# A change to a kernel

A Trainium2 kernel in raw Bass. Each change is traced through the code before it is run; then its result is given, and at the end why.

## The inputs

From the reference program:

~~~python
kernel_name = 'mk_decoder_postln_d1_seqx_r2_14f615'
~~~

The reference program's inputs, by name, type and shape:

~~~text
x: float32 [16, 512, 512]
ctx_1024: float32 [16, 512, 512]
L0_attn_Wqkv: float32 [1536, 512]
L0_attn_bqkv: float32 [1536]
L0_attn_Wproj: float32 [512, 512]
L0_attn_bproj: float32 [512]
L0_attn_scale: float32 []
L0_xattn_wqg: float32 [512]
L0_xattn_bqg: float32 [512]
L0_xattn_wkg: float32 [512]
L0_xattn_bkg: float32 [512]
L0_xattn_wvg: float32 [512]
L0_xattn_bvg: float32 [512]
L0_xattn_wql: float32 [512]
L0_xattn_bql: float32 [512]
L0_xattn_wkl: float32 [512]
L0_xattn_bkl: float32 [512]
L0_xattn_wvl: float32 [512]
L0_xattn_bvl: float32 [512]
L0_xattn_wp: float32 [512]
L0_xattn_bp: float32 [512]
L0_ffn_Wr: float32 [512, 8]
L0_ffn_br: float32 [8]
L0_ffn_W1: float32 [8, 512, 2048]
L0_ffn_b1: float32 [8, 2048]
L0_ffn_W2: float32 [8, 2048, 512]
L0_ffn_b2: float32 [8, 512]
~~~

## The kernel

This version passes the check below. Parts that the changes do not touch are left out, as marked.

~~~python
import numpy as np
import concourse.bass as bass
from concourse import mybir
from contextlib import ExitStack
F32 = mybir.dt.float32
F32R = mybir.dt.float32r
U32 = mybir.dt.uint32
ALU = mybir.AluOpType
ACT = mybir.ActivationFunctionType
AX = mybir.AxisListType
P = 128
NB = 16
T = 512
C = 512
CC = C // P
TT = T // P
HD = 32
NH = C // HD
XH = 4
DFF = 2048
FC = DFF // P
NE = 8
SEG = P // TT
SUM = 32
EPS_DEN = 0.001
EPS_LN = 1e-05
XSCALE = float(C) ** -0.5
HALVES = 2 * FC
JOBS = 3 * CC
NQ = 3
NR = 2
NW = 4
NX = 3
EARLY = 6
LAST = FC - 4
def upto(batch, per, n):
    due = min(batch * per + n, NB * per)
    return due if due > 0 else None
def inside(b):
    return 0 <= b < NB
def plan(usual, *first):
    return np.array(list(first) + [usual] * (NB - len(first)))
def at(i, h, slot):
    return next((b for b in range(max(i - 3, 0), min(i + 2, NB)) if slot[b] == HALVES * (i - b) + h), None)
def step(i, h):
    for b in range(max(i - 3, 0), min(i + 2, NB)):
        n = HALVES * (i - b) + h - int(FFN[b])
        if 0 <= n < HALVES and n % 2 == 0:
            return FC * b + n // 2
    return None
JOB = [plan(*p) for p in ((0, 0, -12, -13), (1, 1, -11, -11), (2, 2, -5, -11), (4, 4, -3, -9), (5, 6, -1, -8), (6, 7, 0, -6), (10, 11, 2, 6), (11, 12, 4, 7), (12, 13, 4, 8), (14, 15, 5, 8), (15, 16, 8, 11), (16, 17, 9, 12))]
SPLIT_1 = plan(-1, 16)
LOAD_X = plan(17)
LOAD_CTXT = plan(18)
LOAD_XT = plan(20, 20, -2)
LOAD_CTX = plan(25, 23, 23)
DEN = plan(19, 17, 18)
RALL = plan(20, 18)
SPREAD = plan(21, 20)
HIGH = plan(22, 20, 21)
LOW = plan(23, 21)
PROJECT = plan(25, 23, 25, 26)
CTX_SUM = plan(26, 24, 26, 27)
SPLIT_X = plan(29, 27, 6, 30)
NORM_1 = plan(31, 30, 31, 32)
GRAM = plan(33)
SCORES = plan(34, 33)
CTX_ROW = plan(35, 33)
X_SUM = plan(36, 34)
EXPS = plan(39, 36)
WEIGH = plan(40, 37, 41)
TURN = plan(43, 41, 44)
CONST = plan(44, 43, 45)
ATTEND = plan(45, 43, 46)
NORM_2 = plan(51, 51, 52)
MEAN = plan(54, 53, 55)
ROUTE = plan(56, 54, 57)
CHOOSE = plan(57, 57, 56)
FFN = plan(64, 62)
def build(nc, d, out):
    wq_dram = nc.dram_tensor("wq_scratch", [JOBS, P, 2 * CC * P], F32, kind="Internal").ap()
    with ExitStack() as ctx:
        def sb(name, shape, dt=F32):
            return ctx.enter_context(nc.sbuf_tensor(name, shape, dt))
        def sem(name):
            return ctx.enter_context(nc.semaphore(name))
# ... lines 87 to 89 left out
        we_hi, we_lo = sb("we_hi", [P, NW, 2 * C], F32R), sb("we_lo", [P, NW, 2 * C], F32R)
# ... lines 91 to 93 left out
        xT_hi, xT_lo = sb("xT_hi", [P, CC, T], F32R), sb("xT_lo", [P, CC, T], F32R)
# ... lines 95 to 99 left out
        X = [sb(f"x{n}", [P, TT, C]) for n in range(NX)]
# ... lines 101 to 106 left out
        WKG, BKG, WKL, BKL, WVG, BVG, WVL, BVL = range(8)
# ... lines 108 to 117 left out
        WQG, BQG, WQL, BQL, WP, BP = range(6)
# ... lines 119 to 123 left out
        nbq, wp2 = sb("nbq", [P, 2, XH]), sb("wp2", [P, XH])
        c_col = sb("c_col", [P, XH])
        parts = sb("parts", [P, 2, XH])
        s_x, s_q = sb("s_x", [P, XH]), sb("s_q", [P, 2, XH])
        neg_max, neg_scaled, e_sum, e_rec, e_rec2, k_const = (
            sb(n, [P, 2, XH]) for n in ("neg_max", "neg_scaled", "e_sum", "e_rec", "e_rec2", "k_const"))
        k_all, k_all2 = sb("k_all", [P, XH]), sb("k_all2", [P, XH])
        by_expert, part_logits = sb("by_expert", [P, P]), sb("part_logits", [P, 1])
        logits, top, found = sb("logits", [1, NE]), sb("top", [1, NE]), sb("found", [1, NE], U32)
        idx = sb("idx", [1, NB], U32)
        b1 = sb("b1", [P, 2, FC])
        stats, mv = sb("stats", [P, 3, TT, 6]), sb("mv", [P, 3, TT, 2])
        var_e, rstd, neg_m, shift = (sb(n, [P, 3, TT]) for n in ("var_e", "rstd", "neg_m", "shift"))
        M0, M1, M2, H_PS = (ctx.enter_context(nc.psum_tensor(n, [P, 512], F32)) for n in ("m0", "m1", "m2", "h_ps"))
        acc = [ctx.enter_context(nc.psum_tensor(f"acc{t}", [P, C], F32)) for t in range(TT)]
        AB = [M0, M1]
        den_ps = M0[:, 0:P]
        by_head = M2[:, :].rearrange("p (h e) -> p h e", h=XH)
        col_ps = M2[:, 0:XH * SUM].rearrange("p (h e) -> p h e", h=XH)
        mean_ps, route_ps = M2[:, 0:P], M2[0:1, 0:NE]
        TR_BANK = [M2, M0, M1, M2]
        made, masks_done, preset, heads_mm = sem("made"), sem("masks_done"), sem("preset"), sem("heads_mm")
        small_in, consts_in = sem("small_in"), sem("consts_in")
        rq_in = [sem(f"rq_in{j}") for j in range(JOBS)]
        wp_in, wphi_done, wplo_done = sem("wp_in"), sem("wphi_done"), sem("wplo_done")
# ... lines 149 to 162 left out
        mv_done = [sem(f"mv{n}_done") for n in range(3)]
        ve_done = [sem(f"ve{n}_done") for n in range(3)]
        rstd_done = [sem(f"rstd{n}_done") for n in range(3)]
        nm_done = [sem(f"nm{n}_done") for n in range(3)]
        shift_done = [sem(f"shift{n}_done") for n in range(3)]
# ... lines 168 to 175 left out
        aT_mm, kb_mm, aT_done, kb_done, x1c_done = (sem(n) for n in ("aT_mm", "kb_mm", "aT_done", "kb_done", "x1c_done"))
        out_mm, res2_done = sem("out_mm"), sem("res2_done")
        xsum_done, x2sum_done = sem("xsum_done"), sem("x2sum_done")
        mean_mm, part_done, route_mm, logit_done, top_done, found_done, idx_done = (
            sem(n) for n in ("mean_mm", "part_done", "route_mm", "logit_done", "top_done", "found_done", "idx_done"))
        tr_mm, x2hi_done, x2lo_done = sem("tr_mm"), sem("x2hi_done"), sem("x2lo_done")
        we_in = [sem(f"we_in{s}") for s in range(NR)]
        b1_in = [sem("b1_in0"), sem("b1_in1")]
        whi_done, wlo_done = sem("whi_done"), sem("wlo_done")
        up_mm, h_done, hhi_done, hlo_done, down_mm, acc_mm = (
            sem(n) for n in ("up_mm", "h_done", "hhi_done", "hlo_done", "down_mm", "acc_mm"))
        b2_done, res3_done, stored = [sem("b2_done0"), sem("b2_done1")], sem("res3_done"), sem("stored")
        JOB_MM = (k_mm, v_mm, q_mm)
        x1_rest = a_v[:, :, :, :].rearrange("p v h e -> p v (h e)")
        def bank(a, j):
            return (acc if a == 1 or a == 2 and j < EARLY else AB)[j % 2]
        def out_bank(c, t):
            return (acc[2], acc[3], H_PS, M2)[t] if c == 0 else M2
        def row_bank(c):
            return H_PS[:, :].rearrange("p (h e) -> p h e", h=XH) if c == 0 else by_head
        def numer(a):
            return X[NX - 1] if a == 1 else y
        def qk(a):
            return raw[:, :, :].rearrange("p r (s n) -> p (r s) n", s=2) if a == 1 else xT_raw
        def y_hi(a):
            return x2T_hi if a == 1 else xT_hi
        def y_lo(a):
            return x2T_lo if a == 1 else xT_lo
        def context(c):
            return X[NX - 1] if c == 1 else ctx_tok
        def staged(j):
            return (raw_q, X[1], ctx_T)[j // 4][:, j % 4, :]
        def held(j):
            if j < NQ:
                return wq[:, j, :, :, :].rearrange("p s t n -> p (s t n)")
            if j < NQ + 2 * NW:
                return (we_hi, we_lo)[(j - NQ) // NW][:, (j - NQ) % NW, :]
            return h_hi[:, :, :].rearrange("p t n -> p (t n)")
        def up_bank(b, f):
            return (H_PS, M0, M1, M2)[f - LAST] if b == NB - 1 and f >= LAST else H_PS
        def h_part(usual, last, b, f):
            return last[:, f - LAST, :] if b == NB - 1 and f >= LAST else usual[:, f % 2, :]
        block = ctx.enter_context(nc.Block())
        MADE = 11
# ... lines 220 to 222 left out
        def _(sp):
            def load_raw(j):
                sp.dma_start(staged(j), d["w_qkv"][j]).then_inc(rq_in[j], 16)
            def store_job(j):
                sp.wait_ge(wqhi_done, j + 1)
                sp.wait_ge(wqlo_done, j + 1)
                sp.dma_start(wq_dram[j], held(j).bitcast(F32)).then_inc(wq_st[j % NQ], 16)
            def load_job(a, j):
                if (due := upto(a, CC, j // 3) if j >= NQ else upto(a - 1, CC, CC)) is not None:
                    sp.wait_ge(JOB_MM[j % NQ], due)
                if a == 2:
                    sp.wait_ge(wq_st[j % NQ], 16 * CC)
                sp.dma_start(wq[:, j % NQ, :, :, :].rearrange("p s t n -> p (s t n)").bitcast(F32), wq_dram[j]).then_inc(wq_in[j % NQ], 16)
# ... lines 236 to 245 left out
            sp.dma_start(x1_rest, d["xT"][1, :, 2:4, :]).then_inc(xT1_in, 16)
            sp.dma_start(X[NX - 1][:, :, :].rearrange("p t n -> p (t n)"), d["w_proj"]).then_inc(wp_in, 16)
            sp.dma_start(X[0][:, :, :], d["x_tok"][0]).then_inc(xtok_in, 16)
            sp.dma_start(rows[:, :, :], d["rows"].broadcast_to([P, 8, C])).then_inc(consts_in, 16)
            sp.dma_start(wr[:, :], d["wr"]).then_inc(consts_in, 16)
            sp.dma_start(br[:, :], d["br"]).then_inc(consts_in, 16)
            for i in range(NB + 3):
                for h in range(HALVES):
# ... lines 254 to 256 left out
                                store_job(j)
                            if a > 1 and j + NQ < JOBS:
                                load_job(a, j + NQ)
                            if a > 0 and inside(a + 1) and j + NQ >= JOBS:
                                load_job(a + 1, j + NQ - JOBS)
                    if (z := at(i, h, FFN + 45)) is not None:
                        if z < NB - 1:
                            sp.wait_ge(norm_done, TT * z + TT)
                            sp.dma_start(out[z], X[z % NX][:, :, :]).then_inc(stored, 16)
                        else:
                            for t in range(TT):
                                sp.wait_ge(norm_done, TT * z + t + 1)
                                sp.dma_start(out[z, :, t, :], X[z % NX][:, t, :]).then_inc(stored, 16)
                    if (a := at(i, h, LOAD_X)) is not None and a > 0:
                        if (due := upto(a - NX, 16, 16)) is not None:
                            sp.wait_ge(stored, due)
                        if a == 1:
                            sp.wait_ge(wqlo_done, JOBS)
                        if a == NX - 1:
                            sp.wait_ge(g_mm, 2)
                        sp.dma_start(X[a % NX][:, :, :], d["x_tok"][a]).then_inc(xtok_in, 16)
                    if (a := at(i, h, LOAD_XT)) is not None and a > 0 and inside(a + 1):
                        sp.wait_ge(den_mm, a + 1 if a > 1 else 1)
                        sp.dma_start(xT_raw[:, :, :], d["xT"][a + 1]).then_inc(xT_in, 16)
                    if (a := at(i, h, LOAD_CTX)) is not None:
# ... lines 282 to 293 left out
                        sp.wait_ge(idx_done, c + 1)
                        expert = sp.value_load(idx[0:1, c:c + 1], min_val=0, max_val=NE - 1)
                        if (due := upto(c - 2, FC, FC)) is not None:
                            sp.wait_ge(h_done, due)
                        sp.dma_start(b1[:, c % 2, :], d["b1"][bass.ds(expert, 1)].rearrange("a p f -> p (a f)")).then_inc(b1_in[c % 2], 16)
                    if (g := step(i, h + 5)) is not None:
                        if g >= NR:
                            sp.wait_ge(wlo_done, g - NR + 1)
                        else:
                            sp.wait_ge(den_mm, 2)
                        sp.dma_start(raw[:, g % NR, :],
                                     d["w12"][bass.ds(expert, 1), g % FC].rearrange("a p n -> p (a n)")).then_inc(we_in[g % NR], 16)
            sp.wait_ge(stored, 16 * (NB - 1 + TT))
        @block.gpsimd
        def _(pool):
            for m, value in ((ident, 0.0), (ones, 1.0), (half, -0.5), (low_set, -1.0)):
                pool.memset(m[:, :], value).then_inc(made, 1)
            pool.memset(head_sum[:, :, :], 1.0).then_inc(made, 1)
            pool.memset(zeros, 0.0).then_inc(made, 1)
            twice = head_sum[:, :, :].rearrange("p t (r h) -> p t r h", r=2)
            masks = [(ident[:, :], ALU.not_equal, 1.0, 0, [[-1, P]], 1),
                     (twice, ALU.is_ge, 0.0, 0, [[P, CC], [0, 2], [-HD, NH]], 1),
                     (twice, ALU.is_ge, 0.0, HD - 1, [[-P, CC], [0, 2], [HD, NH]], -1),
                     (low_set[:, :], ALU.is_ge, 0.0, -NH, [[-SEG, TT]], 1),
                     (low_set[:, :], ALU.is_ge, 0.0, SEG - 1, [[SEG, TT]], -1)]
# ... lines 319 to 324 left out
            def rstd_of(n, b):
                pool.wait_ge(ve_done[n], b + 1)
                if (due := upto(b - 1, TT, TT)) is not None:
                    pool.wait_ge((x1_done, x2_done, norm_done)[n], due)
                pool.tensor_tensor(rstd[:, n, :], var_e[:, n, :], half[:, :], ALU.pow).then_inc(rstd_done[n], 1)
                pool.wait_ge(rstd_done[n], b + 1)
                pool.wait_ge(nm_done[n], b + 1)
                pool.tensor_tensor(shift[:, n, :], neg_m[:, n, :], rstd[:, n, :], ALU.mult).then_inc(shift_done[n], 1)
            def rstd_of_tile(t):
                z, one = NB - 1, slice(t, t + 1)
                pool.wait_ge(ve_done[2], z + t + 1)
                pool.tensor_tensor(rstd[:, 2, one], var_e[:, 2, one], half[:, one], ALU.pow).then_inc(rstd_done[2], 1)
                pool.wait_ge(rstd_done[2], z + t + 1)
                pool.wait_ge(nm_done[2], z + t + 1)
                pool.tensor_tensor(shift[:, 2, one], neg_m[:, 2, one], rstd[:, 2, one], ALU.mult).then_inc(shift_done[2], 1)
            def tile_sum(b, done):
                x = X[b % NX]
                pool.tensor_tensor(x_sum[:, :], x[:, 0, :], x[:, 1, :], ALU.add).then_inc(done, 1)
                for t in range(2, TT):
                    pool.wait_ge(done, (TT - 1) * (b - 1) + t - 1)
                    pool.tensor_tensor(x_sum[:, :], x_sum[:, :], x[:, t, :], ALU.add).then_inc(done, 1)
            def diagonal(col, n, done):
                pool.tensor_copy(parts[:, 0, :].bitcast(F32R), col[:, :]).then_inc(high_done, 1)
                pool.wait_ge(high_done, n + 1)
                pool.tensor_tensor(parts[:, 1, :], col[:, :], parts[:, 0, :], ALU.subtract).then_inc(low_done, 1)
                pool.wait_ge(low_done, n + 1)
                pool.tensor_tensor(diag[:, :, :, :].rearrange("p s h e -> p (s h) e"),
                                   ident[:, :].unsqueeze(1).broadcast_to([P, 2 * XH, P]),
                                   parts[:, :, :].rearrange("p s h -> p (s h)").unsqueeze(2).broadcast_to([P, 2 * XH, P]),
                                   ALU.mult).then_inc(done, 1)
            def mix(i, h):
                if (b := at(i, h, FFN)) is not None:
                    pool.wait_ge(idx_done, b + 1)
                    expert = pool.value_load(idx[0:1, b:b + 1], min_val=0, max_val=NE - 1)
                    pool.wait_ge(tr_mm, CC * b + CC)
                    pool.dma_start(X[b % NX][:, :, :], d["b2"][bass.ds(expert, 1), :].unsqueeze(1).broadcast_to([P, TT, C]),
                                   accum_op=ALU.add).then_inc(b2_done[b % 2], 16)
                if (a := at(i, h, NORM_1 + 1)) is not None:
                    pool.wait_ge(x1_done, TT * a + TT)
                    if (due := upto(a - 1, 1, 1)) is not None:
                        pool.wait_ge(mean_mm, due)
                    if a > 0:
                        tile_sum(a, xsum_done)
                if (c := at(i, h, WEIGH + 2)) is not None:
                    pool.wait_ge(kall2_done, c + 1)
                    pool.wait_ge(c_mm, c + 1)
                    pool.wait_ge(diag_done, c + 1)
                    diagonal(k_all2, 2 * c + 1, diag2_done)
                if (z := at(i, h, FFN + 43)) is not None:
                    if z < NB - 1:
                        rstd_of(2, z)
                    else:
                        for t in range(TT):
                            rstd_of_tile(t)
                if (c := at(i, h, CONST + 1)) is not None and c > 0:
                    pool.wait_ge(kb_done, c)
                    pool.wait_ge(g_mm, c + 1)
                    pool.wait_ge(xsum_done, (TT - 1) * c)
                    for t in range(TT):
                        pool.tensor_tensor(X[c % NX][:, t, :], X[c % NX][:, t, :], const_b[:, :], ALU.add).then_inc(x1c_done, 1)
                if (a := at(i, h, LOAD_X + 1)) is not None:
                    pool.wait_ge(xtok_in, 16 * a + 16)
                    pool.dma_start(X[a % NX][:, :, :], d["b_proj"].broadcast_to([P, TT, C]), accum_op=ALU.add).then_inc(xb_done, 16)
                if (c := at(i, h, NORM_2)) is not None:
                    rstd_of(1, c)
                    pool.wait_ge(x2_done, TT * c + TT)
                    pool.wait_ge(sx_mm, c + 1)
                    if c > 0:
                        tile_sum(c, x2sum_done)
                if (a := at(i, h, CTX_SUM + 1)) is not None:
                    pool.wait_ge(csum_done, XH * a + XH)
                    if (due := upto(a - 1, 1, 1)) is not None:
                        pool.wait_ge(kb_mm, due)
                    if (due := upto(a - 1, 1, 1)) is not None:
                        pool.wait_ge(diag2_done, due)
                    diagonal(c_col, 2 * a, diag_done)
                if (a := at(i, h, NORM_1)) is not None:
                    rstd_of(0, a)
# ... lines 403 to 406 left out
        def _(act):
            def split_job(j):
                act.wait_ge(rq_in[j], 16)
                act.activation(held(j)[:, 0:C], staged(j), ACT.Copy).then_inc(wqhi_done, 1)
            def feature(a, cc, n):
                mm, done, col = ((k_mm, ek_done, CC + cc), (q_mm, eq_done, cc))[n]
                act.wait_ge(mm, CC * a + cc + 1)
                if n == 0:
                    if (due := upto(a, CC, cc)) is not None:
                        act.wait_ge(q_done, due)
                else:
                    act.wait_ge(k_done, CC * a + cc + 1)
                ps = bank(a, 3 * cc + 2 * n)
                act.activation(e_f[:, :], ps[:, :], ACT.Exp, bias=sb_qkv[:, col:col + 1], scale=scale[:, 0:1]).then_inc(done, 1)
                act.activation(r_f[:, :], ps[:, :], ACT.Relu, bias=sb_qkv[:, col:col + 1], scale=scale[:, 0:1]).then_inc(done, 1)
            def split_x(a):
                act.wait_ge(xT_in, 16 * a - 16)
                if (due := upto(a - 1 if a > 2 else 0, TT, TT)) is not None:
                    act.wait_ge(proj_mm, due)
                for n in range(2):
                    act.activation(xT_hi[:, 2 * n:2 * n + 2, :], xT_raw[:, 2 * n:2 * n + 2, :], ACT.Copy).then_inc(xhi_done, 1)
            def normalise(n, b):
                x = X[b % NX]
                for t in range(TT if n == 2 or b > 0 else 2):
                    if n == 2 and b == NB - 1:
                        act.wait_ge(shift_done[n], b + t + 1)
                    elif t == 0:
                        act.wait_ge(shift_done[n], b + 1)
                    act.activation(x[:, t, :], x[:, t, :], ACT.Identity, bias=shift[:, n, t:t + 1],
                                   scale=rstd[:, n, t:t + 1]).then_inc((x1_done, x2_done, norm_done)[n], 1)
            def high_part(a, cc):
                act.wait_ge(y_done, CC * a + cc + 1)
                act.activation(y_hi(a)[:, cc, :], numer(a)[:, cc, :], ACT.Copy).then_inc(yhi_done, 1)
            def exps(c, v):
                act.wait_ge(nmax_done, 2 * c + v + 1)
                if (due := upto(c - 1, 4 * XH, 4 * XH)) is not None:
                    act.wait_ge(av_done, due)
                for h in range(XH):
                    act.activation(s_a[:, v, h, :], s_a[:, v, h, :], ACT.Exp, bias=neg_scaled[:, v, h:h + 1],
                                   scale=XSCALE, accum_out=e_sum[:, v, h:h + 1]).then_inc(exp_done, 1)
            def split_x2(b, j):
                act.wait_ge(tr_mm, CC * b + j + 1)
                if b == 0:
                    act.wait_ge(proj_mm, 2 * TT)
                if (due := upto(b - 1, FC, FC)) is not None:
                    act.wait_ge(up_mm, due)
                act.activation(x2T_hi[:, j, :], TR_BANK[j][:, :], ACT.Copy).then_inc(x2hi_done, 1)
            def split_w(g):
                act.wait_ge(we_in[g % NR], 16 * (g // NR) + 16)
                if g >= NW:
                    act.wait_ge(down_mm, g - NW + 1)
                elif g == 0:
                    act.wait_ge(q_mm, 2 * CC)
                    for n in range(NQ):
                        act.wait_ge(wq_st[n], 16 * CC)
                act.activation(we_hi[:, g % NW, :], raw[:, g % NR, :], ACT.Copy).then_inc(whi_done, 1)
            def hidden(b, f):
                n = FC * b + f
                act.wait_ge(up_mm, n + 1)
                if f == 0:
                    act.wait_ge(b1_in[b % 2], 16 * (b // 2) + 16)
                if n >= 2:
                    act.wait_ge(hlo_done, n - 1)
                act.activation(hid[:, f % 2, :], up_bank(b, f)[:, :], ACT.Relu, bias=b1[:, b % 2, f:f + 1]).then_inc(h_done, 1)
                act.wait_ge(h_done, n + 1)
                if b == NB - 1 and f >= LAST:
                    act.wait_ge(proj_mm, NB * TT)
                elif n >= 2:
                    act.wait_ge(down_mm, n - 1)
                act.activation(h_part(h_hi, xT_hi, b, f), hid[:, f % 2, :], ACT.Copy).then_inc(hhi_done, 1)
            def mix(i, h):
                if (b := at(i, h, FFN)) is not None:
# ... lines 479 to 571 left out
        def _(dve):
            def split_job(j):
                dve.wait_ge(wqhi_done, j + 1)
                dve.tensor_tensor(held(j)[:, C:], staged(j), held(j)[:, 0:C].bitcast(F32), ALU.subtract).then_inc(wqlo_done, 1)
            def split_x(a):
                for n in range(2):
                    ns = slice(2 * n, 2 * n + 2)
                    dve.wait_ge(xhi_done, 2 * a + n + 3)
                    if (due := upto(a - 1 if a > 2 else 0, TT, TT)) is not None:
                        dve.wait_ge(proj_mm, due)
                    dve.tensor_tensor(xT_lo[:, ns, :], xT_raw[:, ns, :], xT_hi[:, ns, :].bitcast(F32), ALU.subtract).then_inc(xlo_done, 1)
            def keys(a, cc):
                dve.wait_ge(ek_done, 2 * CC * a + 2 * cc + 2)
                if (due := upto(a, CC, cc)) is not None:
                    dve.wait_ge(qk_done, due)
                dve.scalar_tensor_tensor(k_sum[:, :], e_f[:, :], 1.0, r_f[:, :], ALU.min, ALU.add).then_inc(k_done, 1)
            def values(a, cc):
                dve.wait_ge(v_mm, CC * a + cc + 1)
                dve.wait_ge(k_done, CC * a + cc + 1)
                if (due := upto(a, CC, cc)) is not None:
                    dve.wait_ge(num_done, due)
                dve.scalar_tensor_tensor(kv_sum[:, :], bank(a, 3 * cc + 1)[:, :], b_qkv[:, 2 * CC + cc:2 * CC + cc + 1],
                                         k_sum[:, :], ALU.add, ALU.mult).then_inc(kv_done, 1)
                dve.wait_ge(kv_done, CC * a + cc + 1)
                dve.tensor_tensor_scan(k_sum[:, :], k_sum[:, :], k_sum[:, :], 0.0, ALU.add, ALU.bypass).then_inc(kc_done, 1)
                dve.tensor_tensor_scan(kv_sum[:, :], kv_sum[:, :], kv_sum[:, :], 0.0, ALU.add, ALU.bypass).then_inc(kvc_done, 1)
            def queries(a, cc):
                dve.wait_ge(eq_done, 2 * CC * a + 2 * cc + 2)
                if (due := upto(a, CC, cc)) is not None:
                    dve.wait_ge(num_done, due)
                dve.scalar_tensor_tensor(q[:, :], e_f[:, :], 1.0, r_f[:, :], ALU.min, ALU.add).then_inc(q_done, 1)
                dve.wait_ge(q_done, CC * a + cc + 1)
                dve.wait_ge(kc_done, CC * a + cc + 1)
                if a == 1:
                    dve.wait_ge(wqlo_done, NR * 2)
                else:
                    dve.wait_ge(xlo_done, 2 * a + 4)
                dve.tensor_tensor(qk(a)[:, cc, :], q[:, :], k_sum[:, :], ALU.mult).then_inc(qk_done, 1)
            def numerator(a, cc):
                dve.wait_ge(q_done, CC * a + cc + 1)
                dve.wait_ge(kvc_done, CC * a + cc + 1)
                if a == 1:
                    dve.wait_ge(wplo_done, 1)
                elif a > 1:
                    dve.wait_ge(g_mm, a if a > 2 else 1)
                dve.tensor_tensor(numer(a)[:, cc, :], q[:, :], kv_sum[:, :], ALU.mult).then_inc(num_done, 1)
            def denominator(a):
                dve.wait_ge(den_mm, a + 1)
                if (due := upto(a - 1, TT, TT)) is not None:
                    dve.wait_ge(rall_done, due)
                dve.tensor_scalar(den[:, :].bitcast(F32), den_ps, EPS_DEN, None, ALU.max).then_inc(den_max, 1)
                dve.wait_ge(den_max, a + 1)
                dve.reciprocal(rden[:, :], den[:, :].bitcast(F32)).then_inc(rden_done, 1)
                dve.wait_ge(rden_done, 3 * a + 1)
                dve.tensor_copy(den[:, :], rden[:, :]).then_inc(rden_done, 1)
                dve.wait_ge(rden_done, 3 * a + 2)
                dve.scalar_tensor_tensor(rden[:, :], den[:, :].bitcast(F32), low_rows[:, 0:1], rden[:, :],
                                         ALU.mult, ALU.add).then_inc(rden_done, 1)
            def times_reciprocal(a, cc):
                dve.wait_ge(rb_mm, CC * a + cc + 1)
                dve.wait_ge(num_done, CC * a + cc + 1)
                dve.tensor_tensor(numer(a)[:, cc, :], numer(a)[:, cc, :], AB[(cc + 1) % 2][:, :], ALU.mult).then_inc(y_done, 1)
            def low_part(a, cc):
                dve.wait_ge(yhi_done, CC * a + cc + 1)
                dve.tensor_tensor(y_lo(a)[:, cc, :], numer(a)[:, cc, :], y_hi(a)[:, cc, :].bitcast(F32), ALU.subtract).then_inc(ylo_done, 1)
            def statistics(n, b, t):
                done = (res1_done, res2_done, res3_done)[n]
                dve.wait_ge(done, TT * b + t + 1)
                if (due := upto(b - 1, TT, TT)) is not None:
                    dve.wait_ge(mv_done[n], due)
                dve.bn_stats(stats[:, n, t, :], X[b % NX][:, t, :]).then_inc(st_done[n], 1)
            def moments(n, b, tiles=range(TT)):
                for t in tiles:
                    dve.wait_ge(st_done[n], TT * b + t + 1)
                    if t == 0:
                        if (due := upto(b - 1, 1, 1)) is not None:
                            dve.wait_ge(shift_done[n], due)
                    dve.bn_aggr(mv[:, n, t, :], stats[:, n, t, :]).then_inc(mv_done[n], 1)
                some = slice(tiles[0], tiles[-1] + 1)
                dve.wait_ge(mv_done[n], TT * b + some.stop)
                dve.tensor_scalar(var_e[:, n, some], mv[:, n, some, 1], EPS_LN, None, ALU.add).then_inc(ve_done[n], 1)
                dve.tensor_scalar(neg_m[:, n, some], mv[:, n, some, 0], -1.0, None, ALU.mult).then_inc(nm_done[n], 1)
            def normalise_rest(n):
                dve.wait_ge(shift_done[n], 1)
                for t in range(2, TT):
                    dve.tensor_scalar(X[0][:, t, :], X[0][:, t, :], rstd[:, n, t:t + 1], shift[:, n, t:t + 1],
                                      ALU.mult, ALU.add).then_inc((x1_done, x2_done)[n], 1)
            def residual1(a, t):
                dve.wait_ge(proj_mm, TT * a + t + 1)
                dve.wait_ge(xb_done, 16 * a + 16)
                x = X[a % NX][:, t, :]
                dve.tensor_tensor(x, AB[(t + 1) % 2][:, :], x, ALU.add).then_inc(res1_done, 1)
            def residual2(c, t):
                dve.wait_ge(out_mm, TT * c + t + 1)
                if c > 0:
                    dve.wait_ge(x1c_done, TT * (c - 1) + t + 1)
                x = X[c % NX][:, t, :]
                dve.tensor_tensor(x, out_bank(c, t)[:, :], x, ALU.add).then_inc(res2_done, 1)
            def residual3(z, t):
                if t < TT - 1:
                    dve.wait_ge(acc_mm, (TT - 1) * z + t + 1)
                else:
                    dve.wait_ge(down_mm, FC * z + (FC if z < NB - 1 else LAST + 1))
                dve.wait_ge(b2_done[z % 2], 16 * (z // 2) + 16)
                x = X[z % NX][:, t, :]
                dve.tensor_tensor(x, acc[t][:, :], x, ALU.add).then_inc(res3_done, 1)
            def row(n):
                return rows[:, n, :].rearrange("p (h e) -> p h e", h=XH)
            def per_channel(col):
                return col.unsqueeze(2).broadcast_to([P, XH, P])
            def scores_inner(c):
                dve.wait_ge(g_mm, c + 1)
                if (due := upto(c - 1, 4 * XH, 4 * XH)) is not None:
                    dve.wait_ge(av_done, due)
                for v, wqv in enumerate((WQG, WQL)):
                    dve.tensor_tensor(s_a[:, v, :, :], by_head, per_channel(cols[:, wqv, :]), ALU.mult).then_inc(sc_done, 1)
            def scores_ctx(c):
                dve.wait_ge(cb_done, c + 1)
                for v, bq in enumerate((BQG, BQL)):
                    dve.tensor_tensor(a_v[:, v, :, :], c_sb[:, :, :], per_channel(cols[:, bq, :]), ALU.mult).then_inc(sc_done, 1)
                dve.wait_ge(sc_done, 12 * c + 4)
                for v in range(2):
                    dve.tensor_tensor(s_a[:, v, :, :], s_a[:, v, :, :], a_v[:, v, :, :], ALU.add).then_inc(sc_done, 1)
                for v, wk in enumerate((WKG, WKL)):
                    dve.wait_ge(sc_done, 12 * c + 5 + v)
                    dve.tensor_tensor(s_a[:, v, :, :], s_a[:, v, :, :], row(wk), ALU.mult).then_inc(sc_done, 1)
            def token_sums(c):
                dve.wait_ge(sx_done, c + 1)
                dve.tensor_tensor(s_q[:, 0, :], s_x[:, :], cols[:, WQG, :], ALU.mult).then_inc(sq_done, 1)
                dve.tensor_tensor(s_q[:, 1, :], s_x[:, :], cols[:, WQL, :], ALU.mult).then_inc(sq_done, 1)
                dve.wait_ge(sq_done, 3 * c + 2)
                dve.tensor_tensor(s_q[:, :, :], s_q[:, :, :], nbq[:, :, :], ALU.add).then_inc(sq_done, 1)
            def scores_bias(c):
                dve.wait_ge(sq_done, 3 * c + 3)
                dve.wait_ge(sc_done, 12 * c + 6)
                for v, bk in enumerate((BKG, BKL)):
                    dve.tensor_tensor(a_v[:, v, :, :], row(bk), per_channel(s_q[:, v, :]), ALU.mult).then_inc(sc_done, 1)
            def scores_max(c):
                for v in range(2):
                    dve.wait_ge(sc_done, 12 * c + 9 + v)
                    dve.tensor_tensor(s_a[:, v, :, :], s_a[:, v, :, :], a_v[:, v, :, :], ALU.add).then_inc(sc_done, 1)
                for v in range(2):
                    dve.wait_ge(sc_done, 12 * c + 11 + v)
                    dve.reduce_max(neg_max[:, v, :], s_a[:, v, :, :], AX.X).then_inc(max_done, 1)
                for v in range(2):
                    dve.wait_ge(max_done, 2 * c + v + 1)
                    dve.tensor_scalar(neg_scaled[:, v, :], neg_max[:, v, :], -XSCALE, None, ALU.mult).then_inc(nmax_done, 1)
            def weigh(c, v):
                dve.wait_ge(exp_done, 2 * XH * c + (v + 1) * XH)
                dve.reciprocal(e_rec[:, v, :], e_sum[:, v, :]).then_inc(rec_done, 1)
                dve.wait_ge(rec_done, 2 * c + v + 1)
                dve.tensor_tensor(e_rec2[:, v, :], e_rec[:, v, :], wp2[:, :], ALU.mult).then_inc(rec2_done, 1)
                dve.wait_ge(rec2_done, 2 * c + v + 1)
                if (due := upto(c - 1, 1, 1)) is not None:
# ... lines 726 to 747 left out
            def logit_parts(e):
                dve.wait_ge(mean_mm, e + 1)
                if (due := upto(e - 1, 1, 1)) is not None:
                    dve.wait_ge(part_done, due)
                    dve.wait_ge(route_mm, due)
                dve.scalar_tensor_tensor(by_expert[:, :], mean_ps, 1.0 / T, wr[:, :], ALU.mult, ALU.mult,
                                         accum_out=part_logits[:, 0:1]).then_inc(part_done, 1)
            def choose(e):
                dve.wait_ge(route_mm, e + 1)
                dve.tensor_tensor(logits[:, :], route_ps, br[:, :], ALU.add).then_inc(logit_done, 1)
                dve.wait_ge(logit_done, e + 1)
                dve.max(top[:, :], logits[:, :]).then_inc(top_done, 1)
                dve.wait_ge(top_done, e + 1)
                dve.max_index(found[:, :], top[:, :], logits[:, :]).then_inc(found_done, 1)
                dve.wait_ge(found_done, e + 1)
                dve.tensor_copy(idx[0:1, e:e + 1], found[:, 0:1]).then_inc(idx_done, 1)
            def split_x2(b, j):
                dve.wait_ge(x2hi_done, CC * b + j + 1)
                if (due := upto(b - 1, FC, FC)) is not None:
                    dve.wait_ge(up_mm, due)
                dve.tensor_tensor(x2T_lo[:, j, :], TR_BANK[j][:, :], x2T_hi[:, j, :].bitcast(F32), ALU.subtract).then_inc(x2lo_done, 1)
            def split_w(g):
                dve.wait_ge(whi_done, g + 1)
                if g >= NW:
                    dve.wait_ge(down_mm, g - NW + 1)
                dve.tensor_tensor(we_lo[:, g % NW, :], raw[:, g % NR, :], we_hi[:, g % NW, :].bitcast(F32), ALU.subtract).then_inc(wlo_done, 1)
            def hidden(b, f):
                n = FC * b + f
                dve.wait_ge(hhi_done, n + 1)
                if b == NB - 1 and f >= LAST:
                    dve.wait_ge(proj_mm, NB * TT)
                elif n >= 2:
                    dve.wait_ge(down_mm, n - 1)
                dve.tensor_tensor(h_part(h_lo, xT_lo, b, f), hid[:, f % 2, :], h_part(h_hi, xT_hi, b, f).bitcast(F32), ALU.subtract).then_inc(hlo_done, 1)
# ... lines 782 to 863 left out
            for t in range(CC):
                dve.wait_ge(xhi_done, t + 1)
                dve.tensor_tensor(xT_lo[:, t, :], xT_raw[:, t, :], xT_hi[:, t, :].bitcast(F32), ALU.subtract).then_inc(xlo_done, 1)
                if t != 2:
                    split_job(min(t, 2))
            dve.wait_ge(small_in, 16 * 3)
            dve.tensor_scalar(sb_qkv[:, :], b_qkv[:, :], scale[:, 0:1], None, ALU.mult).then_inc(preset, 1)
            dve.tensor_scalar(nbq[:, 0, :], cols[:, BQG, :], float(T), None, ALU.mult).then_inc(preset, 1)
            dve.tensor_scalar(nbq[:, 1, :], cols[:, BQL, :], float(T), None, ALU.mult).then_inc(preset, 1)
            dve.tensor_scalar(wp2[:, :], cols[:, WP, :], 2.0, None, ALU.mult).then_inc(preset, 1)
            dve.wait_ge(made, MADE)
            dve.reduce_sum(low_rows[:, :], low_set[:, :], AX.X).then_inc(preset, 1)
            dve.wait_ge(preset, 5)
            for i in range(NB + 3):
                for h in range(HALVES):
                    mix(i, h)
                    if (g := step(i, h + 2)) is not None and g < NB * FC - 1:
                        split_w(g)
                    if (g := step(i, h - 1)) is not None:
                        if g == NB * FC - FC + LAST + 1:
                            split_w(NB * FC - 1)
                        hidden(g // FC, g % FC)
                    if (z := at(i, h, FFN + 33)) is not None:
                        for t in range(TT):
                            residual3(z, t)
                            if z == NB - 1:
                                statistics(2, z, t)
                                moments(2, z, [t])
        @block.tensor
        def _(pe):
            def keep_busy(bank, n):
                for _ in range(n):
                    pe.matmul(bank[:, 0:P], ones[:, :], ones[:, :], start=True, stop=True)
            def qkv(a, cc, part):
                j = 3 * cc + part
                if a == 0:
                    pe.wait_ge(wqhi_done, j + 1)
                    pe.wait_ge(wqlo_done, j + 1)
                if a > 1:
                    pe.wait_ge(wq_in[j % NQ], 16 * (CC * (a - 2) + cc + 1))
                if part == 0 and cc > 0:
# ... lines 905 to 925 left out
            def denominator(a):
                pe.wait_ge(qk_done, CC * a + CC)
                pe.wait_ge(kv_done, CC * a + CC)
                if a == 1:
                    pe.wait_ge(res1_done, TT)
                for cc in range(CC):
                    for s in range(TT):
                        last = pe.matmul(M0[s * SEG:s * SEG + SEG, 0:P], head_sum[:, cc, :], qk(a)[:, cc, s * P:s * P + P],
                                         start=(cc == 0), stop=(cc == CC - 1))
                last.then_inc(den_mm, 1)
            def spread_reciprocal(a, cc):
                if cc == 0:
                    pe.wait_ge(rall_done, TT * a + TT)
                    pe.wait_ge(eq_done, 2 * CC * a + 2 * CC)
                if cc == 1:
                    pe.wait_ge(den_max, a + 1)
                if cc >= 2:
                    pe.wait_ge(y_done, CC * a + cc - 1)
                pe.matmul(AB[(cc + 1) % 2][:, :], head_all[:, cc, :], rden_all[:, :], start=True, stop=True).then_inc(rb_mm, 1)
# ... lines 945 to 960 left out
            def gram(c):
                pe.wait_ge(x1_done, TT * c + TT)
                pe.wait_ge(ctx_in, 16 * c + 16)
                if (due := upto(c - 1, TT, TT)) is not None:
                    pe.wait_ge(res2_done, due)
                if (due := upto(c - 1, CC, CC)) is not None:
                    pe.wait_ge(x2lo_done, due)
                for h in range(XH):
                    hs = slice(h * P, h * P + P)
                    for t in range(TT):
                        last = pe.matmul(by_head[:, h, :], X[c % NX][:, t, hs], context(c)[:, t, hs], start=(t == 0), stop=(t == TT - 1))
                last.then_inc(g_mm, 1)
            def ctx_sums(c):
                pe.wait_ge(diag_done, c + 1)
                if c > 0:
                    pe.wait_ge(sc_done, 12 * c + 2)
                pe.matmul(row_bank(c), ones_r[:, :], diag[:, 0, :, :], start=True, stop=False)
                pe.matmul(row_bank(c), ones_r[:, :], diag[:, 1, :, :], start=False, stop=True).then_inc(c_mm, 1)
# ... lines 979 to 993 left out
            def means(e):
                pe.wait_ge(res2_done, TT * e + TT)
                if e > 0:
                    pe.wait_ge(x2sum_done, (TT - 1) * e)
                for t in range(TT if e == 0 else 1):
                    if e == 0:
                        pe.wait_ge(x2_done, t + 1)
                    for j in range(CC):
                        js = slice(j * P, j * P + P)
                        last = pe.matmul(mean_ps[j * SEG:j * SEG + SEG, :], ones[:, 0:SEG], X[0][:, t, js] if e == 0 else x_sum[:, js],
                                         start=(t == 0), stop=(t == TT - 1 or e > 0))
                last.then_inc(mean_mm, 1)
            def route(e):
                if e == 0:
                    pe.wait_ge(experts_done, 1)
                pe.wait_ge(part_done, e + 1)
                pe.matmul(route_ps, part_logits[:, :], expert_sum[:, :], start=True, stop=True).then_inc(route_mm, 1)
            def attention_T(c):
                pe.wait_ge(asum_done, c + 1)
                pe.wait_ge(sx_done, c + 1)
                for h in range(XH):
                    last = pe.transpose(M2[:, h * P:h * P + P], a_v[:, 0, h, :], ident[:, :])
                last.then_inc(aT_mm, 1)
            def constants(c):
                pe.wait_ge(diag2_done, c + 1)
                pe.wait_ge(aT_done, c + 1)
                for t in range(TT if c == 0 else 1):
                    ps = out_bank(c, t)[:, :].rearrange("p (h e) -> p h e", h=XH)
                    pe.matmul(ps, ones_r[:, :], diag[:, 0, :, :], start=True, stop=False)
                    last = pe.matmul(ps, ones_r[:, :], diag[:, 1, :, :], start=False, stop=(c > 0))
                last.then_inc(kb_mm, 1)
# ... lines 1025 to 1037 left out
            def transpose_x2(b, j):
                if j == 0:
                    pe.wait_ge(x2_done, TT * b + TT)
                    pe.wait_ge(logit_done, b + 1)
                if j in (1, 2):
                    if (due := upto(b + 1, TT, TT + 1 - j)) is not None:
                        pe.wait_ge(res1_done, due)
                if j == 3:
                    pe.wait_ge(x2lo_done, CC * b + 1)
                for t in range(TT):
                    last = pe.transpose(TR_BANK[j][:, t * P:t * P + P], X[b % NX][:, t, j * P:j * P + P], ident[:, :])
                last.then_inc(tr_mm, 1)
# ... lines 1050 to 1066 left out
            def down(b, f):
# ... lines 1068 to 1070 left out
                for t in range(TT):
                    ts = slice(t * P, t * P + P)
                    if f == 0:
                        if (due := upto(b - 1, TT, t + 1)) is not None:
                            pe.wait_ge(res3_done, due)
                        if b == 0 and t == 0:
                            pe.wait_ge(kv_done, 2 * CC + EARLY // 3)
                        if b == 0 and t == 1:
                            pe.wait_ge(eq_done, 4 * CC + 2 * (EARLY // 3))
                    for n, (hx, wx) in enumerate(((h_hi, we_hi), (h_hi, we_lo), (h_lo, we_hi))):
                        last = pe.matmul(acc[t][:, :], hx[:, f % 2, ts], wx[:, g % NW, C:], start=(f == 0 and n == 0),
                                         stop=(f == FC - 1 and n == 2))
                    if f == FC - 1 and t < TT - 1:
                        last.then_inc(acc_mm, 1)
                last.then_inc(down_mm, 1)
            def down_last():
                b = NB - 1
                early = [(t, f) for t in range(2) for f in range(LAST, FC - 1)] + [(t, FC - 1) for t in range(2)]
                for t, f in early + [(t, f) for t in range(2, TT) for f in range(LAST, FC)]:
                    ts = slice(t * P, t * P + P)
                    g = FC * b + f
                    if t == 0:
                        pe.wait_ge(hhi_done, g + 1)
                        pe.wait_ge(hlo_done, g + 1)
                    for n, (hx, wx) in enumerate(((xT_hi, we_hi), (xT_hi, we_lo), (xT_lo, we_hi))):
                        last = pe.matmul(acc[t][:, :], hx[:, f - LAST, ts], wx[:, g % NW, C:], start=False,
                                         stop=(f == FC - 1 and n == 2))
                    if f == FC - 1:
                        last.then_inc(acc_mm if t < TT - 1 else down_mm, 1)
            def mix(i, h):
                if (b := at(i, h, FFN)) is not None:
                    transpose_x2(b, 3)
                for j, slot in enumerate(JOB):
                    if (a := at(i, h, slot)) is not None:
                        qkv(a, j // 3, j % 3)
                if (c := at(i, h, GRAM)) is not None:
                    gram(c)
                if (c := at(i, h, CTX_ROW)) is not None:
                    ctx_sums(c)
                if (c := at(i, h, X_SUM)) is not None:
                    x_sums(c)
                if (c := at(i, h, TURN)) is not None:
                    if c == 0:
                        keep_busy(acc[2], 8)
                    attention_T(c)
                if (c := at(i, h, CONST)) is not None:
                    constants(c)
                for t in range(TT):
                    if (c := at(i, h, ATTEND + t)) is not None:
                        attend(c, t)
                if (a := at(i, h, DEN)) is not None:
                    if a == 0:
                        pe.wait_ge(masks_done, 3)
                        keep_busy(M2, 14)
                    denominator(a)
                for n in range(2):
                    if (a := at(i, h, SPREAD + n)) is not None:
                        spread_reciprocal(a, 2 * n)
                        spread_reciprocal(a, 2 * n + 1)
                if (c := at(i, h, MEAN)) is not None:
                    means(c)
                if (c := at(i, h, ROUTE)) is not None:
                    route(c)
                if (c := at(i, h, FFN - 1)) is not None:
                    for j in range(3):
                        transpose_x2(c, j)
                for t in range(TT):
                    if (a := at(i, h, PROJECT + t)) is not None:
                        project(a, t)
# ... lines 1140 to 1157 left out
def kernel(**inputs):
# ... lines 1159 to 1162 left out
    def tokens(x):
        return x.reshape(NB, TT, P, C).transpose(0, 2, 1, 3)
    def channels(x):
        return x.transpose(0, 2, 1).reshape(NB, CC, P, T).transpose(0, 2, 1, 3)
    def column(v):
        return v.reshape(-1, P).T
    def weights(w):
        return w.T.reshape(CC, P, -1).transpose(1, 0, 2)
# ... lines 1171 to 1196 left out
    for name, a in laid.items():
        a = np.ascontiguousarray(a)
        arrays[f"in_{name}"] = a
        d[name] = nc.dram_tensor(f"in_{name}", a.shape, mybir.dt.from_np(a.dtype), kind="ExternalInput").ap()
    out = nc.dram_tensor("out_dram", (NB, P, TT, C), F32, kind="ExternalOutput").ap()
# ... lines 1202 to 1206 left out
~~~

## The check

Each version is built for the chip and then run in the instruction-level simulator with its race detector on. The run must end, and the outputs must be finite and agree with the reference within bounds. A version can fail by a data race, a semaphore race, a deadlock, NaN or inf, wrong values, a read of memory that it has not written, or a refusal by the build. The simulator fills memory that was never written with NaN and refuses most reads of bytes that still belong to an earlier tile.

## Change 1, to the kernel above

~~~diff
--- before.py
+++ after.py
@@ -33,6 +33,7 @@
 NX = 3
 EARLY = 6
 LAST = FC - 4
+HC = C // 2
 def upto(batch, per, n):
     due = min(batch * per + n, NB * per)
     return due if due > 0 else None
@@ -133,6 +134,7 @@
         idx = sb("idx", [1, NB], U32)
         b1 = sb("b1", [P, 2, FC])
         stats, mv = sb("stats", [P, 3, TT, 6]), sb("mv", [P, 3, TT, 2])
+        half_stats = sb("half_stats", [P, 2, 6])
         var_e, rstd, neg_m, shift = (sb(n, [P, 3, TT]) for n in ("var_e", "rstd", "neg_m", "shift"))
         M0, M1, M2, H_PS = (ctx.enter_context(nc.psum_tensor(n, [P, 512], F32)) for n in ("m0", "m1", "m2", "h_ps"))
         acc = [ctx.enter_context(nc.psum_tensor(f"acc{t}", [P, C], F32)) for t in range(TT)]
@@ -185,6 +187,7 @@
         up_mm, h_done, hhi_done, hlo_done, down_mm, acc_mm = (
             sem(n) for n in ("up_mm", "h_done", "hhi_done", "hlo_done", "down_mm", "acc_mm"))
         b2_done, res3_done, stored = [sem("b2_done0"), sem("b2_done1")], sem("res3_done"), sem("stored")
+        rest_mm, left_mm, half_sum, half_st, right_done = sem("rest_mm"), sem("left_mm"), sem("half_sum"), sem("half_st"), sem("right_done")
         JOB_MM = (k_mm, v_mm, q_mm)
         x1_rest = a_v[:, :, :, :].rearrange("p v h e -> p v (h e)")
         def bank(a, j):
@@ -266,7 +269,10 @@
                         else:
                             for t in range(TT):
                                 sp.wait_ge(norm_done, TT * z + t + 1)
-                                sp.dma_start(out[z, :, t, :], X[z % NX][:, t, :]).then_inc(stored, 16)
+                                cs = slice(0, C if t < TT - 1 else HC)
+                                sp.dma_start(out[z, :, t, cs], X[z % NX][:, t, cs]).then_inc(stored, 16)
+                            sp.wait_ge(right_done, 1)
+                            sp.dma_start(out[z, :, TT - 1, HC:], X[z % NX][:, TT - 1, HC:]).then_inc(stored, 16)
                     if (a := at(i, h, LOAD_X)) is not None and a > 0:
                         if (due := upto(a - NX, 16, 16)) is not None:
                             sp.wait_ge(stored, due)
@@ -303,7 +309,7 @@
                             sp.wait_ge(den_mm, 2)
                         sp.dma_start(raw[:, g % NR, :],
                                      d["w12"][bass.ds(expert, 1), g % FC].rearrange("a p n -> p (a n)")).then_inc(we_in[g % NR], 16)
-            sp.wait_ge(stored, 16 * (NB - 1 + TT))
+            sp.wait_ge(stored, 16 * (NB - 1 + TT + 1))
         @block.gpsimd
         def _(pool):
             for m, value in ((ident, 0.0), (ones, 1.0), (half, -0.5), (low_set, -1.0)):
@@ -432,7 +438,8 @@
                         act.wait_ge(shift_done[n], b + t + 1)
                     elif t == 0:
                         act.wait_ge(shift_done[n], b + 1)
-                    act.activation(x[:, t, :], x[:, t, :], ACT.Identity, bias=shift[:, n, t:t + 1],
+                    cs = slice(0, HC if n == 2 and b == NB - 1 and t == TT - 1 else C)
+                    act.activation(x[:, t, cs], x[:, t, cs], ACT.Identity, bias=shift[:, n, t:t + 1],
                                    scale=rstd[:, n, t:t + 1]).then_inc((x1_done, x2_done, norm_done)[n], 1)
             def high_part(a, cc):
                 act.wait_ge(y_done, CC * a + cc + 1)
@@ -675,6 +682,27 @@
                 dve.wait_ge(b2_done[z % 2], 16 * (z // 2) + 16)
                 x = X[z % NX][:, t, :]
                 dve.tensor_tensor(x, acc[t][:, :], x, ALU.add).then_inc(res3_done, 1)
+            def last_tile():
+                z, t = NB - 1, TT - 1
+                x = X[z % NX][:, t, :]
+                dve.wait_ge(rest_mm, 1)
+                dve.wait_ge(b2_done[z % 2], 16 * (z // 2) + 16)
+                dve.tensor_tensor(x, acc[t][:, :], x, ALU.add).then_inc(res3_done, 1)
+                dve.wait_ge(res3_done, TT * z + TT)
+                for n, done in enumerate((left_mm, down_mm)):
+                    cs = slice(n * HC, n * HC + HC)
+                    dve.wait_ge(done, 1 if n == 0 else FC * z + LAST + 1)
+                    dve.tensor_tensor(x[:, cs], AB[n][:, 0:HC], x[:, cs], ALU.add).then_inc(half_sum, 1)
+                    dve.wait_ge(half_sum, n + 1)
+                    dve.bn_stats(half_stats[:, n, :], x[:, cs]).then_inc(half_st, 1)
+                dve.wait_ge(half_st, 2)
+                dve.bn_aggr(mv[:, 2, t, :], half_stats[:, :, :].rearrange("p n s -> p (n s)")).then_inc(mv_done[2], 1)
+                dve.wait_ge(mv_done[2], TT * z + TT)
+                dve.tensor_scalar(var_e[:, 2, t:TT], mv[:, 2, t:TT, 1], EPS_LN, None, ALU.add).then_inc(ve_done[2], 1)
+                dve.tensor_scalar(neg_m[:, 2, t:TT], mv[:, 2, t:TT, 0], -1.0, None, ALU.mult).then_inc(nm_done[2], 1)
+                dve.wait_ge(shift_done[2], z + TT)
+                dve.tensor_scalar(x[:, HC:], x[:, HC:], rstd[:, 2, t:TT], shift[:, 2, t:TT],
+                                  ALU.mult, ALU.add).then_inc(right_done, 1)
             def row(n):
                 return rows[:, n, :].rearrange("p (h e) -> p h e", h=XH)
             def per_channel(col):
@@ -884,11 +912,13 @@
                             split_w(NB * FC - 1)
                         hidden(g // FC, g % FC)
                     if (z := at(i, h, FFN + 33)) is not None:
-                        for t in range(TT):
+                        for t in range(TT if z < NB - 1 else TT - 1):
                             residual3(z, t)
                             if z == NB - 1:
                                 statistics(2, z, t)
                                 moments(2, z, [t])
+                        if z == NB - 1:
+                            last_tile()
         @block.tensor
         def _(pe):
             def keep_busy(bank, n):
@@ -1089,14 +1119,27 @@
                 for t, f in early + [(t, f) for t in range(2, TT) for f in range(LAST, FC)]:
                     ts = slice(t * P, t * P + P)
                     g = FC * b + f
+                    if t == TT - 1 and f >= FC - 2:
+                        continue
                     if t == 0:
                         pe.wait_ge(hhi_done, g + 1)
                         pe.wait_ge(hlo_done, g + 1)
                     for n, (hx, wx) in enumerate(((xT_hi, we_hi), (xT_hi, we_lo), (xT_lo, we_hi))):
                         last = pe.matmul(acc[t][:, :], hx[:, f - LAST, ts], wx[:, g % NW, C:], start=False,
-                                         stop=(f == FC - 1 and n == 2))
+                                         stop=(n == 2 and f == (FC - 1 if t < TT - 1 else FC - 3)))
                     if f == FC - 1:
-                        last.then_inc(acc_mm if t < TT - 1 else down_mm, 1)
+                        last.then_inc(acc_mm, 1)
+                    if t == TT - 1 and f == FC - 3:
+                        last.then_inc(rest_mm, 1)
+                for half_n, done in enumerate((left_mm, down_mm)):
+                    ts = slice(T - P, T)
+                    ws = slice(C + half_n * HC, C + half_n * HC + HC)
+                    for f in range(FC - 2, FC):
+                        g = FC * b + f
+                        for n, (hx, wx) in enumerate(((xT_hi, we_hi), (xT_hi, we_lo), (xT_lo, we_hi))):
+                            last = pe.matmul(AB[half_n][:, 0:HC], hx[:, f - LAST, ts], wx[:, g % NW, ws],
+                                             start=(f == FC - 2 and n == 0), stop=(f == FC - 1 and n == 2))
+                    last.then_inc(done, 1)
             def mix(i, h):
                 if (b := at(i, h, FFN)) is not None:
                     transpose_x2(b, 3)
~~~

### Trace

1. The diff, hunk by hunk.
- `HC = C // 2` = 256.
- New SBUF tensor `half_stats` [P, 2, 6], 48 bytes per partition.
- Five new semaphores: `rest_mm, left_mm, half_sum, half_st, right_done`.
- SP store of the last batch: tile 3 is stored as columns 0:256 after `norm_done`, and 256:512 after `right_done`.
- SP final wait: `16 * (NB - 1 + TT + 1)`.
- ACT `normalise`: for n=2, b=15, t=3 only columns 0:256.
- DVE `last_tile()`: adds acc[3], then M0 and M1 halves, with statistics on halves, moments, and normalisation of the right half.
- DVE main loop: z=15 runs three tiles, then `last_tile()`.
- PE `down_last`: tile 3 skips f=14, 15 into acc[3]; those go to AB[0][:, 0:256] and AB[1][:, 0:256].

2. Counts on `stored`. Batches 0..14 give 15 increments of 16, the last batch gives 4+1 = 5. The total is 20·16, and the wait is 16·(15+4+1) = 320. They agree. `upto(a - NX, 16, 16)` reaches only a=15, so due ≤ 16·13 = 208, which the extra store cannot meet early: it is issued after all loads of X.

3. PE order in `down_last`. `early` = (0,12),(0,13),(0,14),(1,12),(1,13),(1,14),(0,15),(1,15), then t=2 with f=12..15, then t=3 with f=12..15. LAST = 12, FC = 16. For t=3, f=12 and 13 run; f=14, 15 hit `continue`, which precedes only the t==0 waits, so no wait is lost. FC-3 = 13, so stop falls at f=13 n=2 and `rest_mm` gets 1. `acc_mm` gets one increment for each of t=0, 1, 2, as before. `down_mm` is incremented once, at the end of the second half, replacing the old t=3 f=15 increment.

4. `down_mm` count. For b=15, `down` runs for f=0..11 presumably, each giving one, so 15·16+12 = 252; `down_last` gives 253. The wait is `FC * z + LAST + 1` = 240+13 = 253. It matches the old residual3 wait. `left_mm` 1 arrives after the left half.

5. Are M0 and M1 free when the last halves are written? `up_bank` for b=15, f=12..15 gives H_PS, M0, M1, M2, so f=13 uses M0 and f=14 uses M1. ACT's Relu in `hidden` reads them: `act.activation(hid[...], up_bank(b, f)[:, :], ...)`, incrementing `h_done`, and then the Copy increments `hhi_done`. PE's `down_last` waits at t=0 for `hhi_done` ≥ g+1 and `hlo_done` ≥ g+1 for f=12..15. The Copy follows `act.wait_ge(h_done, n + 1)`, so hhi_done for f=13 and f=14 implies both Relus completed. By the time tile 3 runs, (0,15) has waited for hhi_done 256. The readers are done and ordered before PE's writes. DVE's `hidden` does not read the bank.

6. Other users of M0 and M1 near the end: `transpose_x2(15, 1..2)` writes M0 and M1, and split_x2 on ACT and DVE read them before up for b=15; DVE's reading is signalled by `x2lo_done`, which up must need for x2T_lo. Projection and times_reciprocal for batch 15 are far earlier. Up's own writes on M0 and M1 precede on the same PE queue, and their readers are closed above. No later user of M0 or M1 exists in batch 15.

7. Accumulation bits. The first half-matmul has start=True in M0, clearing the bank's bits on all quadrants and overwriting; five more matmuls follow without start in columns 0:256. M1 likewise. Different banks, so neither start clears the other's bits. Output is [128, 256] fp32, 1 KiB in one bank. wx slice: `C + half_n*256` to +256, so 512:768 and 768:1024 of 1024, correct. The operands we_hi slot g % 4 with g=254, 255 give 2 and 3. Slots are not overwritten, as 255 is the last step. The moving operand is F32R and the stationary is xT_hi[:, 2 or 3, 384:512], right for tile 3.

8. Does PE wait for `whi_done` and `wlo_done` of g=254, 255? The up matmul of those g needs the same rows of we_hi and we_lo, columns 0:512 and the full slot written by one instruction, so up's waits cover it on the same queue. Up is left out in lines 1050 to 1066, but the passing tiles t=0 rest on the same data, before the new reads in queue order.

9. DVE `last_tile` first add: waits `rest_mm` 1 and b2_done[1] ≥ 16·7+16 = 128, correct for z=15. It reads acc[3] after f=0..13. PE no longer writes acc[3]. PE writes M0 meanwhile, another bank. Does `down_mm` reordering leave acc[3] complete? f=0..11 by `down`, f=12, 13 above: yes. Then `res3_done` ≥ 4·15+4 = 64: tiles 0..2 give 63, this one 64. Good.

10. Halves: n=0 waits left_mm 1, reads M0[:, 0:256] and X's left half, writes in place, half_sum 1, wait, bn_stats over 256 into half_stats[:, 0]. n=1 reads M1. PE writes M1 while DVE reads M0: separate banks. One PSUM input per instruction, the other in SBUF. The right-half add writes columns 256:512, disjoint from the left bn_stats. In these steps tile 3 of X is read by DVE only.

11. bn_aggr: 12 values per partition, two groups of 6. Does equal-count aggregation give the right mean and variance? Each bn_stats emits its groups' counts, means and variance terms, and both halves hold 256 elements, so whether weighting is by count or equal the result is the same. The input [P, 12] follows the [P, 6] form used elsewhere, widened by a multiple of six. The Trainium skill does not say more about this instruction.

12. mv write. Old moments waited for shift_done[2] only at t==0; for tile 3 of z=15, mv[:, 2, 3] was last read by var_e and neg_m of batch 14 on DVE. Tile 0's moments(2,15,[0]) waited shift_done[2] ≥ 15 earlier on this queue, implying Pool read batch 14's var_e and neg_m, which followed those reads. mv_done[2] total: 60+3, then 64; the wait is 64. ve_done[2]: 15+4 = 19; rstd_of_tile(3) waits z+t+1 = 19. nm_done likewise. st_done[2] stops at 63; its only printed use is the moments wait, needing at most 63 now.

13. rstd overwrites for t=3: norm_done for batch 14 was passed by ACT. In rstd_of_tile no such wait is printed, but DVE's new tile does not change that order: the left-half add follows rest_mm and the sequence is later than before only in part. Is an order still there? residual for batch 15 adds into X[0]; the old chain is through Pool's ve_done wait, unaltered, and down_mm is still waited before bn_aggr.

14. Right half: DVE waits shift_done[2] ≥ 15+4 = 19, which rstd_of_tile(3) raises after reading rstd. Shift at 19 implies rstd done at 19, since Pool waits rstd_done. DVE tensor_scalar writes x[:, 256:], two [P,1] fp32 pointer scalars. ACT writes x[:, 0:256] at the same time: disjoint bytes. ACT's left read follows shift, which follows DVE's bn_stats. Does the DVE wait block Pool? Pool needs ve and nm, already issued: no cycle. x[:, HC:] was written by DVE's n=1 add, waited through half_sum 2.

15. SP: after norm_done 64 it stores columns 0:256, then right_done 1 and 256:512. The pool's final steps are reached without SP. Semaphore count: the five new ones sit on top of a large list; the printed part cannot be totalled, with rq_in 12, norm groups of 15 and many others, perhaps near 150. SBUF growth is 48 bytes.

16. Weighing. The riskiest new access is PE's start into M0 and M1 while ACT's Relus of f=13, 14 read them; `pe.wait_ge(hhi_done, g + 1)` at t=0 closes it. The 12-wide bn_aggr is the remaining mild doubt, and equal counts close its arithmetic. The forecast is a pass.

Verdict before the run: it passes the check (chance of passing: 85 in 100).

### Result

The version passed the check. It also gave the right result on a Trainium2 chip.

## Why change 1 passed

A near version failed with a data race:

~~~text
PsumBankConflict: PSUM bank conflict (core 0): DVE READ(acc3) and the earlier PE WRITE(acc3) both use PSUM bank 7, partitions 0-31, and nothing orders them: the earlier instruction is PE instruction #10885 and engine DVE is only synchronized with PE instructions through #10879.
Prior Instruction I-27998 :  PE Matmult out=[dt.float32@acc3_set+256:[[512, 128], [1, 256]]] in=[dt.float32r@we_hi_set+3840:[[4096, 128], [1, 256]], dt.float32r@xT_lo_set+1920:[[2048, 128], [1, 128]]] start_tensor_calc=False stop_tensor_calc=True tile_size=(128, 128) tile_position=(0, 0)  update:S[down_mm]++1
[cut]
~~~

From that version to this one:

~~~diff
--- before.py
+++ after.py
@@ -188,5 +188,5 @@
             sem(n) for n in ("up_mm", "h_done", "hhi_done", "hlo_done", "down_mm", "acc_mm"))
         b2_done, res3_done, stored = [sem("b2_done0"), sem("b2_done1")], sem("res3_done"), sem("stored")
-        left_mm, half_sum, half_st, right_done = sem("left_mm"), sem("half_sum"), sem("half_st"), sem("right_done")
+        rest_mm, left_mm, half_sum, half_st, right_done = sem("rest_mm"), sem("left_mm"), sem("half_sum"), sem("half_st"), sem("right_done")
         JOB_MM = (k_mm, v_mm, q_mm)
         x1_rest = a_v[:, :, :, :].rearrange("p v h e -> p v (h e)")
@@ -686,8 +686,12 @@
                 z, t = NB - 1, TT - 1
                 x = X[z % NX][:, t, :]
+                dve.wait_ge(rest_mm, 1)
+                dve.wait_ge(b2_done[z % 2], 16 * (z // 2) + 16)
+                dve.tensor_tensor(x, acc[t][:, :], x, ALU.add).then_inc(res3_done, 1)
+                dve.wait_ge(res3_done, TT * z + TT)
                 for n, done in enumerate((left_mm, down_mm)):
                     cs = slice(n * HC, n * HC + HC)
                     dve.wait_ge(done, 1 if n == 0 else FC * z + LAST + 1)
-                    dve.tensor_tensor(x[:, cs], acc[t][:, cs], x[:, cs], ALU.add).then_inc(half_sum, 1)
+                    dve.tensor_tensor(x[:, cs], AB[n][:, 0:HC], x[:, cs], ALU.add).then_inc(half_sum, 1)
                     dve.wait_ge(half_sum, n + 1)
                     dve.bn_stats(half_stats[:, n, :], x[:, cs]).then_inc(half_st, 1)
@@ -1123,15 +1127,17 @@
                     for n, (hx, wx) in enumerate(((xT_hi, we_hi), (xT_hi, we_lo), (xT_lo, we_hi))):
                         last = pe.matmul(acc[t][:, :], hx[:, f - LAST, ts], wx[:, g % NW, C:], start=False,
-                                         stop=(f == FC - 1 and n == 2))
+                                         stop=(n == 2 and f == (FC - 1 if t < TT - 1 else FC - 3)))
                     if f == FC - 1:
                         last.then_inc(acc_mm, 1)
+                    if t == TT - 1 and f == FC - 3:
+                        last.then_inc(rest_mm, 1)
                 for half_n, done in enumerate((left_mm, down_mm)):
-                    ts, cs = slice(C - P, C), slice(half_n * HC, half_n * HC + HC)
+                    ts = slice(T - P, T)
                     ws = slice(C + half_n * HC, C + half_n * HC + HC)
                     for f in range(FC - 2, FC):
                         g = FC * b + f
                         for n, (hx, wx) in enumerate(((xT_hi, we_hi), (xT_hi, we_lo), (xT_lo, we_hi))):
-                            last = pe.matmul(acc[TT - 1][:, cs], hx[:, f - LAST, ts], wx[:, g % NW, ws], start=False,
-                                             stop=(half_n == 1 and f == FC - 1 and n == 2))
+                            last = pe.matmul(AB[half_n][:, 0:HC], hx[:, f - LAST, ts], wx[:, g % NW, ws],
+                                             start=(f == FC - 2 and n == 0), stop=(f == FC - 1 and n == 2))
                     last.then_inc(done, 1)
             def mix(i, h):
~~~

The change could most easily have broken where DVE starts consuming tile 3 while PE is still computing it. The rule is that two engines may not touch one PSUM bank × quadrant unordered, even at disjoint columns. The Trainium skill's PSUM page states it, and the near version's message enforces it.

There, both halves accumulated in `acc[TT - 1][:, cs]`. DVE, released by `left_mm`, read the left columns while PE wrote the right ones (`acc3_set+256`, which increments `down_mm`), all in bank 7. DVE was synchronized through PE #10879, likely the left half's last matmul. The flagged #10885 is six matmuls on, which matches the right half's two steps of three.

Here the halves go to `AB[half_n][:, 0:HC]`, M0 and M1, so DVE reads M0 while PE writes M1. M1 is read only after `down_mm` reaches 253. The rest of tile 3 stays in `acc[t]`, read after `dve.wait_ge(rest_mm, 1)`, and `continue` stops PE writing acc[3] after f=13.

Reusing M0 and M1 is safe against ACT's Relus of f=13 and f=14, because PE waits `hhi_done` up to 256 before tile 3. Each bank's own `start=(f == FC - 2 and n == 0)` clears only that bank's bits.

The trace in hindsight. The forecast was right. Steps 9 and 10 decided it: acc[3] is read only after `rest_mm`, and DVE reads M0 while PE writes M1, "separate banks". The near version failed on exactly that point. Step 5 closed the other risk, reuse of M0 and M1 after ACT's Relus.

The recounts hold: `stored` 320, `down_mm` 253, `b2_done` 128, `res3_done` 64, `ve_done` and `shift_done` 19.

Step 4's 252 ("presumably"), the up waits in steps 6 and 8 and the semaphore total in step 15 rested on left-out lines. Step 13 left the rstd overwrite loosely argued. The passing run settles these, and the 12-wide `bn_aggr` of step 11, for the checker; the chip run gave right values.

To carry over. When an accumulation is split by columns so that another engine can read one part early, check that the parts lie in different PSUM banks, and that the earlier readers of any reused bank have finished before its first new write.
